# A change to a kernel

A Trainium2 kernel in raw Bass. Each change is traced through the code before it is run; then its result is given, and at the end why.

## The inputs

From the reference program:

~~~python
kernel_name = 'mk_gnn_resnorm_d4_gnn_r16_1fafc5'
~~~

The reference program's inputs, by name, type and shape:

~~~text
x: float32 [3125, 96]
src: int32 [53125]
dst: int32 [53125]
edge_attr_32: float32 [53125, 32]
L1_gnn_W1_msg: float32 [96, 96]
L1_gnn_W1_edge: float32 [32, 96]
L1_gnn_W1_root: float32 [96, 96]
L1_gnn_b1: float32 [96]
L1_gnn_W2_msg: float32 [96, 96]
L1_gnn_W2_edge: float32 [32, 96]
L1_gnn_W2_root: float32 [96, 96]
L1_gnn_b2: float32 [96]
L3_gnn_W1: float32 [96, 96]
L3_gnn_b1: float32 [96]
L3_gnn_gn_weight: float32 [96]
L3_gnn_gn_bias: float32 [96]
L3_gnn_gn_mean_scale: float32 [96]
L3_gnn_W2: float32 [96, 96]
L3_gnn_b2: float32 [96]
~~~

## The kernel

This version passes the check below. Parts that the changes do not touch are left out, as marked.

~~~python
import concourse.bass as bass
from concourse import mybir
from contextlib import ExitStack, contextmanager
F32 = mybir.dt.float32
F16 = mybir.dt.float16
BF16 = mybir.dt.bfloat16
I32 = mybir.dt.int32
ALU = mybir.AluOpType
ACT = mybir.ActivationFunctionType
X_AXIS = mybir.AxisListType.X
N, F, E = 3125, 96, 53125
P = 125
T = N // P
C = E // P
SRC_MID = N // 2
# ... lines 16 to 19 left out
W = 5
S = P // W
# ... lines 22 to 24 left out
WIN = 125
HOT = P + 1
PADS = 3 * (E + 2 * WIN) // P
BW = 4
# ... lines 29 to 35 left out
BLK = 4
BANK = 512
G = 5
GE = G * P
WEIGHTS_AT = 227808
# ... lines 41 to 44 left out
ET = 128
NE_T = 416
EP = NE_T * ET
CH = 104
GT = 4
GW = GT * ET
# ... lines 51 to 60 stand in the diff
EARLY = 2 * FROM_POOL
STATES_EARLY = 1
# ... lines 63 to 66 left out
AE = 4 * 32
HP = 80
NPREP = 50
DEEP = 3
PREP = 32 * E // (HP * NPREP)
# ... lines 72 to 74 left out
        self.eng, self.sem, self.n = eng, sem, 0
# ... lines 76 to 82 left out
    def sem(name):
        made.append(nc.alloc_semaphore(name=name))
        return made[-1]
# ... lines 86 to 88 left out
def build(nc, x, src, dst, src_cols, ea_t, w, out):
    top = ExitStack()
    with top:
        def keep(name, shape, dt):
            return top.enter_context(nc.sbuf_tensor(name, shape, dt))
        def sem(name):
            return top.enter_context(nc.semaphore(name))
        table = keep("counts", [128, T, ATW], F16)
        at = table[0:P, :, :]
        ident = keep("ident", [128, 128], F32)
        ident16 = keep("ident16", [128, 128], F16)
# ... lines 100 to 104 left out
        ends = keep("ends", [P, 3, T], F32)
# ... lines 106 to 109 left out
        src_d = nc.dram_tensor("sources", (1, EP), F16).ap()
# ... lines 111 to 114 left out
        ctx = dict(nc=nc, sem=sem, at=at, table=table, ident=ident, ident16=ident16, dinv=dinv, dinv_lo=dinv_lo, dsqrt=dsqrt,
# ... lines 116 to 119 left out
        ctx["ea_d"] = nc.dram_tensor("attr_halves", (2, 32, E), F16).ap()
# ... lines 121 to 125 left out
        xs = rows[:, :, :].bitcast(F32)[0:P, :, :]
        build_counts(ctx, src, dst, xs, x)
        with ExitStack() as st:
            hs = hop_state(ctx, st, "l0", teleports=False)
            weights = FirstWeights(ctx, "c1w", "W1_msg", "W1_root", "b1")
            stored = hops(ctx, "l0", hs, xs, 1.0, 0.0, 2, norm=xs, out=xs_d, halves=AttrHalves(ctx, st, "l0a", weights), later=True)
        convs_at = -(-nc.sbuf_base // 32) * 32
        ctx["wide"] = nc.alloc_sbuf_tensor_at("l2_wide", [P, N], F32, offset=convs_at)
        xs2 = nc.alloc_sbuf_tensor_at("x_state_back", [P, T, F], F32, offset=convs_at + BACK_AT)
# ... lines 135 to 141 stand in the diff
            result = ConvResult(ctx, "c1r", rows)
            with phase_semaphores(nc) as phase_sem:
# ... lines 144 to 153 left out
        xs = xs2
        keep("wide_and_state", [128, BACK_AT // 4 + T * F], F32)
        with ExitStack() as st:
            hs = hop_state(ctx, st, "l2")
# ... lines 158 to 167 left out
def build_counts(c, src, dst, xs, x):
    nc, at, table, ident, ident16 = c["nc"], c["at"], c["table"], c["ident"], c["ident16"]
    deg = c["deg"]
    with ExitStack() as st:
        sem = st.enter_context(phase_semaphores(nc))
        def sb(name, shape, dt=F32):
            return st.enter_context(nc.sbuf_tensor(f"b_{name}", shape, dt))
# ... lines 175 to 178 left out
        low, hot = sb("low", [WIN, 2, S, 128], F16), sb("hot", [WIN, 2, S, HOT], F16)
# ... lines 180 to 182 left out
        lane = sb("lane", [128, 128], F16)
# ... lines 184 to 188 left out
        ones = sb("ones", [P, 2], F16)
        pv, pvf, first = sb("pv", [P, 1], I32), sb("pvf", [P, 1]), sb("first", [P, 1])
# ... lines 191 to 212 left out
        off, off25, lo_key, hot_key = (sb(n, [WIN, 1]) for n in ("off", "off25", "lo_key", "hot_key"))
        low_f, hot_f = sb("low_f", [WIN, 128], F16), sb("hot_f", [WIN, P], F16)
        digit_f, tile_f = sb("digit_f", [WIN, 2 * P - W], F16), sb("tile_f", [WIN, 2 * T - 1], F16)
        loops, y, e, root = (keys_flat[:, k * 2 * T:(k + 1) * 2 * T].bitcast(F32) for k in range(4))
# ... lines 217 to 222 left out
        (s_pv, s_zero, s_ids, s_lane, s_ident, s_below, s_count, s_at_row, s_signs, s_begin, s_ch, s_pad) = (
            sem(f"b_{n}") for n in ("pv", "zero", "ids", "lane", "ident", "below", "count", "at_row", "signs", "begin", "ch", "pad"))
        s_row, s_win = ([sem(f"b_{n}{g}") for g in range(GN)] for n in ("row", "win"))
        (s_turned, s_keys, s_hot, s_pe, s_flush, s_digit, s_by_f, s_idx, s_idx_out, s_ceil, s_clear) = (
            sem(f"b_{n}") for n in ("turned", "keys", "hot", "pe", "flush", "digit", "by_f", "idx", "idx_out", "ceil", "clear"))
        s_padded, s_asked, s_srcf = (sem(f"b_{n}") for n in ("padded", "asked", "srcf"))
        (s_gate, s_step, s_load, s_hot2, s_bank2, s_added, s_tri, s_end, s_sq, s_root, s_edges, s_less) = (
            sem(f"b_{n}") for n in ("gate", "step", "load", "hot2", "bank2", "added", "tri", "end", "sq", "root", "edges", "less"))
# ... lines 231 to 546 left out
                v.tensor_scalar(c["ends"][:, 0, :], ps_misc[0:P, 0:T], 1.0, 0.0, ALU.subtract, ALU.max)
def stay_warm(pe, bank, ident16, n):
    for _ in range(n):
        pe.matmul(bank[:, 0:128], ident16[:, :], ident16[:, :], start=True, stop=True, skip_group_check=True)
def row_vector(c, name, n):
    return c["w"][name].rearrange("(o f) -> o f", o=1).to_broadcast([n, F])
def hop_state(c, st, tag, teleports=True):
    nc = c["nc"]
    def sb(name, shape, dt):
        return st.enter_context(nc.sbuf_tensor(f"{tag}_{name}", shape, dt))
# ... lines 557 to 560 left out
        wide = c["wide"]
        h.update(cf_next=sb("cf_next", [P, T], F32), cl_next=sb("cl_next", [P, T], F32),
                 wide=wide, xa=wide[:, 0:T * F].rearrange("p (t f) -> p t f", f=F),
                 clo=wide[:, T * F:(T + HB) * F].rearrange("p (b f) -> p b f", f=F))
    else:
        h.update(clo=sb("clo", [P, HB_FIRST, F], F32))
# ... lines 567 to 569 left out
        def sb(name, dt):
            return st.enter_context(c["nc"].sbuf_tensor(f"{tag}_{name}", [HP, DEEP, PREP], dt))
        self.zeros, self.weights = weights.zeros, weights
        self.s_zeros, self.s_cleared = c["sem"](f"{tag}_zeros"), c["sem"](f"{tag}_cleared")
        self.scan_v = c["scan_d"][0:EP, :].rearrange("(g p j) f -> g p (j f)", j=GT, p=ET)
        self.raw, self.hi, self.lo = sb("raw", F32), sb("hi", F16), sb("lo", F16)
        self.s_raw, self.s_put_hi, self.s_put_lo = (
            [c["sem"](f"{tag}_{n}{k}") for k in range(DEEP)] for n in ("raw", "put_hi", "put_lo"))
        self.s_hi, self.s_lo = c["sem"](f"{tag}_hi"), c["sem"](f"{tag}_lo")
# ... lines 579 to 604 left out
    def gpsimd(self, pool):
        def cast(n):
            pool.wait_ge(self.s_raw[n % DEEP], 16 * (n // DEEP) + 16)
            if n >= DEEP:
                pool.wait_ge(self.s_put_hi[n % DEEP], 16 * (n // DEEP))
            pool.tensor_copy(self.hi[:, n % DEEP, :], self.raw[:, n % DEEP, :]).then_inc(self.s_hi, 1)
        def lower(n):
            pool.wait_ge(self.s_hi, n + 1)
            if n >= DEEP:
                pool.wait_ge(self.s_put_lo[n % DEEP], 16 * (n // DEEP))
            pool.tensor_tensor(self.lo[:, n % DEEP, :], self.raw[:, n % DEEP, :], self.hi[:, n % DEEP, :],
                               ALU.subtract).then_inc(self.s_lo, 1)
        pool.memset(self.zeros[:, :], 0.0).then_inc(self.s_zeros, 1)
        cast(0)
        for n in range(NPREP):
            if n + 1 < NPREP:
                cast(n + 1)
            lower(n)
class RowNorm:
    def __init__(self, c, st, tag, xs, sq, n=G):
        self.c, self.xs, self.n = c, xs, n
        nc = c["nc"]
        self.sq = sq
        self.mean, self.var = (
            st.enter_context(nc.sbuf_tensor(f"{tag}_{k}", [P, n], F32)) for k in ("mean", "var"))
        self.s_mid, self.s_sq, self.s_var, self.s_root = (c["sem"](f"{tag}_{k}") for k in ("mid", "sq", "var", "root"))
        self.groups = 0
        self.s_scale = c["sem"](f"{tag}_scale")
# ... lines 633 to 648 left out
        last = v.tensor_tensor(self.y_lo[:, gs], y, self.c["dinv_lo"][:, gs], ALU.mult)
        return last if g == T // self.n - 1 else last.then_inc(self.s_scale, 1)
    def gpsimd(self, pool, g, s_read, s_done):
        x, y = (a[:, g * self.n:(g + 1) * self.n] for a in (self.xs, self.y))
        pool.wait_ge(s_read, g + 1)
        pool.tensor_tensor(x, x, bc(y, F), ALU.mult).then_inc(s_done, 1)
    def scalar(self, act, g):
        act.wait_ge(self.s_mid, g + 1)
        act.activation(self.sq, self.xs[:, g * self.n:(g + 1) * self.n, :], ACT.Square).then_inc(self.s_sq, 1)
        act.wait_ge(self.s_var, g + 1)
        act.activation(self.y[:, g * self.n:(g + 1) * self.n], self.var[:, :], ACT.Sqrt).then_inc(self.s_root, 1)
class TileNorm:
    def __init__(self, c, st, tag, xs, junk):
        self.xs, self.junk = xs, junk
        nc = c["nc"]
        self.total, self.less, self.sq = (st.enter_context(nc.sbuf_tensor(f"{tag}_{k}", [P, T], F32)) for k in ("total", "less", "sq"))
        self.var, self.y, self.e = (st.enter_context(nc.sbuf_tensor(f"{tag}_{k}", [P, G], F32)) for k in ("var", "y", "e"))
        self.s_x, self.s_sum, self.s_less, self.s_sq, self.s_var, self.s_root = (
            c["sem"](f"{tag}_{k}") for k in ("x", "sum", "less", "sq", "var", "root"))
# ... lines 668 to 674 left out
    def root_of(self, act, g):
        act.wait_ge(self.s_var, g + 1)
        act.activation(self.y[:, :], self.var[:, :], ACT.Sqrt).then_inc(self.s_root, 1)
# ... lines 678 to 697 left out
    nc, sem, at = c["nc"], c["sem"], c["at"]
# ... lines 699 to 703 left out
        idle = st.enter_context(nc.psum_tensor(f"{tag}_idle", [128, BANK], F32))
        s_ch, s_pre, s_prehi, s_cl, s_b = (sem(f"{tag}_{n}") for n in ("ch", "pre", "prehi", "cl", "b"))
        s_pe, s_clo, s_w, s_uf, s_hi, s_u = (sem(f"{tag}_{n}") for n in ("pe", "clo", "w", "uf", "hi", "u"))
# ... lines 707 to 739 left out
                def one(hop, t, n, last_hop):
                    if n <= banks:
                        return
                    pe.wait_ge(s_w, n)
                    for k in range(T):
                        if t == 0:
                            pe.wait_ge(s_u, n + k)
                        last = product(hop, t, k)
                    last.then_inc(s_pe, 1)
# ... lines 749 to 769 left out
                def one(hop, t, n, last_hop):
                    b = t % banks
                    act.wait_ge(s_pe, n)
                    act.wait_ge(s_w, n)
                    act.activation(clo[:, b, :], ps[0:P, b, F:2 * F], ACT.Copy, scale=cl[:, t:t + 1]).then_inc(s_clo, 1)
                    if not last_hop:
                        if xa is not None:
                            act.wait_ge(s_uf, n)
                        else:
                            act.wait_ge(s_w, n + banks)
                        act.activation(u[(hop + 1) % 2][:, t, 0:F], uf[:, t, :], ACT.Copy, scale=1.0 / LO).then_inc(s_hi, 1)
                    elif rn:
                        if t >= 1:
                            rn.total_of(act, t - 1)
                        if t >= 2:
                            rn.squares_of(act, t - 2)
                        if t >= G + 2 and t % G == 2:
                            rn.root_of(act, t // G - 1)
# ... lines 788 to 816 left out
                def one(hop, t, n, last_hop):
                    b = t % banks
                    v.wait_ge(s_clo, n)
                    v.scalar_tensor_tensor(uf[:, t, :], ps[0:P, b, 0:F], cf[:, t:t + 1], clo[:, b, :],
                                           ALU.mult, ALU.add).then_inc(s_w, 1)
                    v.wait_ge(s_w, n + banks)
                    if xa is not None:
                        v.tensor_tensor(uf[:, t, :], uf[:, t, :], xa[:, t, :], ALU.add).then_inc(s_uf, 1)
                    if not last_hop:
                        v.wait_ge(s_hi, n)
                        v.scalar_tensor_tensor(u[(hop + 1) % 2][:, t, F:2 * F], u[(hop + 1) % 2][:, t, 0:F], -LO,
                                               uf[:, t, :], ALU.mult, ALU.add).then_inc(s_u, 1)
                        return
                    if xa is not None:
                        v.wait_ge(s_uf, n)
                    if rn is None:
                        v.tensor_scalar(uf[:, t, :], uf[:, t, :], c["dsqrt"][:, t:t + 1], None, ALU.mult)
                        return
                    v.scalar_tensor_tensor(norm[:, t, :], uf[:, t, :], c["dsqrt"][:, t:t + 1], norm[:, t, :],
                                           ALU.mult, ALU.add).then_inc(rn.s_x, 1)
                    if t >= 1:
                        rn.mean_of(v, t - 1)
                    if t >= G + 1 and t % G == 1:
                        rn.var_of(v, t // G - 1)
                    if t >= G + 2 and t % G == 2:
                        rn.finish(v, ch, t // G - 1).then_inc(s_out, 1)
# ... lines 843 to 848 left out
def node_product(c, tag, xs, w1, w2=None, bias=None, hs=None, first=None, y16=None, conv=None, parked=None, head=None, weights=None):
    nc, sem, ident = c["nc"], c["sem"], c["ident"]
# ... lines 851 to 865 stand in the diff
        par = first.par if first else None
# ... lines 867 to 885 stand in the diff
            def _(sp):
                if conv:
                    for g in range(2):
                        conv.load_root(sp, g)
                    conv.stored(sp)
                if w2:
# ... lines 892 to 898 stand in the diff
                    head.sync(sp, wf)
                    yv = node_view(c["y_d"])
                    for a, b in zip(cuts, cuts[1:]):
                        sp.wait_ge(s_o, -(-b // per))
                        for ps in (slice(0, WHOLE), slice(WHOLE, P)):
                            sp.dma_start(yv[ps, a:b, :], y[ps, a:b, :]).then_inc(head.s_y, 16)
                    if parked:
                        sp.wait_ge(*parked)
# ... lines 907 to 918 stand in the diff
                    pe.wait_ge(s_c, i + 1)
                    if i >= 2:
                        pe.wait_ge(s_a, i - 1)
# ... lines 922 to 925 left out
                for i in range(NT if graph_norm else 2):
                    turn(i)
                    if graph_norm and i == 0:
                        pe.wait_ge(s_w, n_w)
                    if graph_norm and i:
                        first_product(i - 1)
# ... lines 932 to 937 stand in the diff
                for b, r in enumerate(batches):
                    while done < NT and needed_by(done, b):
# ... lines 940 to 961 stand in the diff
                        act.wait_ge(s_m, 1)
                        act.wait_ge(s_a, i + 1)
# ... lines 964 to 967 left out
                    for i, r in enumerate(turns):
                        act.wait_ge(s_y, i + 1)
                        act.activation(xt[0:F, r.start * P:r.stop * P], py[0:F, i % 2, 0:len(r) * P], ACT.Identity,
                                       bias=par[:, 3:4], accum_out=part[:, i:i + 1]).then_inc(s_a, 1)
# ... lines 972 to 984 left out
                if conv:
# ... lines 986 to 992 stand in the diff
                    for b, r in enumerate(batches):
# ... lines 994 to 1011 stand in the diff
            def _(v):
                ch = Chain(v, s_ch)
                if graph_norm:
                    total, shift, square, middle, from_shift, more = (col[:, k:k + 1] for k in (7, 8, 1, 9, 10, 11))
                    for i, r in enumerate(turns):
                        if i == 3:
# ... lines 1018 to 1024 stand in the diff
                    ch(v.scalar_tensor_tensor(col[:, 0:1], total, -1.0 / N, par[:, 2:3], ALU.mult, ALU.mult))
                    ch(v.scalar_tensor_tensor(middle, total, 1.0 / N, shift, ALU.mult, ALU.add))
# ... lines 1027 to 1036 left out
                    ch(v.tensor_tensor(col[:, 4:5], col[:, 3:4], par[:, 0:1], ALU.mult))
                    v.scalar_tensor_tensor(col[:, 5:6], col[:, 0:1], col[:, 4:5], par[:, 1:2], ALU.mult, ALU.add).then_inc(s_m, 1)
# ... lines 1039 to 1054 stand in the diff
class FirstWeights:
    def __init__(self, c, tag, w1, w2, bias):
# ... lines 1057 to 1070 stand in the diff
            return st.enter_context(c["nc"].sbuf_tensor(f"{tag}_{name}", shape, F32))
        self.c, self.names, self.vectors = c, (w, first), ("gn_weight", "gn_bias", "gn_scale", bias)
        self.wc, self.wa, self.par = sb("w", [F, F]), sb("wa", [F, F]), sb("par", [F, 4])
        self.s_w = c["sem"](f"{tag}_w")
    def sync(self, sp):
        for to, name in zip((self.wc, self.wa), self.names):
            sp.dma_start(to[:, :], self.c["w"][name]).then_inc(self.s_w, 16)
        with self.c["nc"].allow_non_contiguous_dma(reason="vectors of F values, one to a partition"):
            for i, name in enumerate(self.vectors):
                sp.dma_start(self.par[:, i:i + 1], self.c["w"][name].rearrange("(f o) -> f o", o=1)).then_inc(self.s_w, 16)
class ConvHead:
# ... lines 1082 to 1114 stand in the diff
        v.tensor_scalar(wf[:, :], wf[:, :], YS, None, ALU.mult).then_inc(self.s_wf, 1)
        v.wait_ge(self.s_wf, 1)
        v.tensor_copy(we[:, :], wf[:, :]).then_inc(self.s_we, 1)
        v.wait_ge(self.s_we, 1)
        v.tensor_tensor(we[64:AE, :], wf[64:AE, :], we[64:AE, :], ALU.subtract).then_inc(self.s_we, 1)
# ... lines 1120 to 1131 stand in the diff
        def sb(name, shape, dt):
            return st.enter_context(nc.sbuf_tensor(f"{tag}_{name}", shape, dt))
        rows = result.rows
        gat = rows[:, 0:2 * FROM_POOL, :].rearrange("p (k j) f -> p k j f", k=2)
# ... lines 1136 to 1155 stand in the diff
        s_ea, s_mk = ([sem(f"{tag}_{n}{k}") for k in range(AHEAD)] for n in ("ea", "mk"))
        s_st = [sem(f"{tag}_st{k}") for k in range(2)]
        result.s_st = s_st
        s_ch = sem(f"{tag}_ch")
        scan_v = c["scan_d"][0:EP, :].rearrange("(g p j) f -> g p j f", j=GT, p=ET)
        halves_v = ea_d.rearrange("h r e -> (h r) e")
        with nc.Block(no_gpsimd_drain=True) as block:
            @block.sync
            def _(sp):
                def load_group(i, g, width):
                    n = i * GT + g
                    k = n % AHEAD
                    sp.wait_ge(s_msg, n + 1 + GT - AHEAD)
                    for q in (0, AE // 2):
# ... lines 1170 to 1176 stand in the diff
                for i in range(N_IT):
                    if i == 2:
                        if ends:
                            sp.wait_ge(s_ends, 1)
                        sp.dma_start(need[:, :], c["deg"][P - 1:P, :].bitcast(I32)).then_inc(s_need, 16)
# ... lines 1182 to 1188 stand in the diff
            def _(pool):
                for s in (s_msg, s_scan, s_tr, s_back):
# ... lines 1191 to 1194 left out
                def room(i, j):
                    step, late = divmod(j, 3)
                    if late == 0:
                        pool.wait_ge(s_msg, (i + 1) * GT + step + 1)
                    else:
                        pool.wait_ge(s_took, (i + 1) * (NC - 1) + 2 * step + late)
# ... lines 1201 to 1206 stand in the diff
                                room(i - 2, j)
                            pool.indirect_dma_start(
# ... lines 1209 to 1228 left out
            def _(pe):
                def messages(i, g):
# ... lines 1231 to 1239 left out
                    for j in range(GT):
                        t = g * GT + j
                        to = msg[0:F, k, j * ET:(j + 1) * ET]
                        row = gat[:, i % 2, t, :] if t < FROM_POOL else taken_rows(t - FROM_POOL, 1)[:, 0, :]
# ... lines 1244 to 1275 stand in the diff
                    pe.wait_ge(s_scan, n + (GT + 1))
                    for j in range(GT):
                        last = pe.transpose(tr[0:ET, g % 2, j * F:(j + 1) * F], scanned[0:F, g % 2, j * ET:(j + 1) * ET], ident[0:F, 0:F])
                    last.then_inc(s_tr, 1)
# ... lines 1280 to 1292 stand in the diff
                    takes(i + 1, 2, 3)
                    turn_back(i, 0)
# ... lines 1295 to 1300 left out
                turn_back(last_it, 3)
            @block.vector
# ... lines 1303 to 1318 stand in the diff
                    v.wait_ge(s_mk[n % AHEAD], 16 * (n // AHEAD) + 16)
                    v.wait_ge(s_tr, n + (GT - 1))
                    v.wait_ge(s_scan, n + GT)
                    v.wait_ge(s_msg, n + (GT + 1))
                    v.tensor_tensor_scan(scanned[0:F, k, :], mk[:, n % AHEAD, :], msg[0:F, k, :],
# ... lines 1324 to 1335 stand in the diff
                    end, low, tile = (c["ends"][:, k, :] for k in range(3))
                    ch(v.tensor_scalar(tile, end, (GW - 1) / 2.0, 1.0 / GW, ALU.subtract, ALU.mult))
# ... lines 1338 to 1359 left out
            def _(act):
# ... lines 1361 to 1368 left out
                def send_back(i, g):
                    n = i * GT + g
                    act.wait_ge(s_st[g % 2], 32 * i + 16 * (g // 2) + 16)
                    act.wait_ge(s_tr, n + (GT + 1))
                    act.activation(back[:, g % 2, :], tr[0:ET, g % 2, 0:GT * F], ACT.Copy, scale=1.0 / YS).then_inc(s_back, 1)
# ... lines 1374 to 1381 stand in the diff
                evacuate(0)
                for i in range(N_IT):
# ... lines 1384 to 1392 stand in the diff
                    send_back(i, 2)
                send_back(last_it, 3)
class ConvResult:
    def __init__(self, c, tag, rows):
        self.c, self.rows, self.res, self.root, self.state = c, rows, rows[:, :, :].bitcast(F32), None, None
        self.s_maxima = [c["sem"](f"{tag}_maxima{g}") for g in range(T // G)]
        self.s_root = [c["sem"](f"{tag}_root{g}") for g in range(T // G)]
        self.s_ready = c["sem"](f"{tag}_ready")
# ... lines 1401 to 1407 left out
    def gpsimd(self, pool):
        self.stored(pool)
        for t in range(EARLY, T):
            self.gather(pool, t)
# ... lines 1412 to 1421 left out
    def vector(self, v, ch, g):
        res, root = (a[0:P, g * G:(g + 1) * G, :] for a in (self.res, self.root))
        v.wait_ge(self.s_root[g], 32)
        v.wait_ge(self.s_maxima[g], 16 * G)
        ch(v.tensor_tensor(root, root, res, ALU.add))
        ch(v.scalar_tensor_tensor(res, root, 0.01, root, ALU.mult, ALU.max))
        v.sem_inc(self.s_ready, 1)
def sixteen_and_one(c, tag, h, conv, norm, keep, teleport, count, last):
    nc, sem, at = c["nc"], c["sem"], c["at"]
# ... lines 1431 to 1434 left out
        idle = st.enter_context(nc.psum_tensor(f"{tag}_idle", [128, BANK], F32))
        s_ch, s_pre, s_prehi, s_cl, s_xa = (sem(f"{tag}_{n}") for n in ("ch", "pre", "prehi", "cl", "xa"))
        s_pe, s_clo, s_w, s_uf, s_hi, s_u, s_normed = (sem(f"{tag}_{n}") for n in ("pe", "clo", "w", "uf", "hi", "u", "normed"))
# ... lines 1438 to 1647 left out
~~~

## The check

Each version is built for the chip and then run in the instruction-level simulator with its race detector on. The run must end, and the outputs must be finite and agree with the reference within bounds. A version can fail by a data race, a semaphore race, a deadlock, NaN or inf, wrong values, a read of memory that it has not written, or a refusal by the build. The simulator fills memory that was never written with NaN and refuses most reads of bytes that still belong to an earlier tile. The race detector takes semaphore waits and drains, with what follows from them, as order. Queue order serves between TensorE's matmuls and transposes, except in the row-tile case below; on another engine it does not order a compute instruction's write after an earlier compute instruction's read, whatever the distance. It also counts as data races, when nothing orders them, two engines on one PSUM bank and 32-partition quadrant, reads included; two matmuls from different row tiles of one tiling mode into one bank and quadrant; and two Pool instructions in which different Q7 cores both read or both write the same 16 partitions, the cores being counted from each operand's start partition. A wait on an engine's compute instruction covers its earlier compute instructions. Most reads of SBUF or PSUM bytes last written under another tensor's name are refused, padding included.

## Change 1, to the kernel above

~~~diff
--- before.py
+++ after.py
@@ -51,10 +51,18 @@
 IT = 16
 N_IT = NE_T // IT
 FROM_POOL = 11
+TAKEN = IT - FROM_POOL
+NB = -(-TAKEN // 2)
 RESULTS_BEFORE = {0: (0, 1), 2: (2,), 4: (3,), 7: (4,)}
 CHUNKS = tuple(range(3 * h, 3 * h + 3) for h in range(7)) + (range(21, 25),)
 NC = len(CHUNKS)
 SLOTS = (0, 3, 6, 9)
+FIRST_SLOTS = 3
+HOT_BEHIND = {1: 0, 3: 1, 5: 2, 6: 3, 8: 4, 10: 5}
+TAKE_BEHIND = {3: 0, 5: 1, 7: 2, 8: 3, 10: 4, 12: 5}
+IN_PRODUCT = len(TAKE_BEHIND)
+BLK_W2 = 3
+XT_BLOCKS = 3
 RING = 13
 ACCS = 4
 AHEAD = 3
@@ -135,7 +143,11 @@
         with ExitStack() as s1:
             ring_hot = s1.enter_context(nc.sbuf_tensor("conv_hot", [P, RING, (IT - FROM_POOL) * ET], F16))
             ctx["hot"] = ring_hot
-            ctx["root"] = nc.alloc_sbuf_tensor_at("conv_root", [P, T, F], F32, offset=convs_at + 2 * RING * (IT - FROM_POOL) * ET - 4 * T * F)
+            ctx["scanned"] = s1.enter_context(nc.sbuf_tensor("conv_scanned", [F, 2, GW], F32))
+            ctx["back"] = s1.enter_context(nc.sbuf_tensor("conv_back", [ET, 2, GT * F], F32))
+            behind = convs_at + 2 * RING * (IT - FROM_POOL) * ET + 2 * 4 * GW + 2 * 4 * GT * F
+            ctx["root"] = nc.alloc_sbuf_tensor_at("conv_root", [P, T, F], F32, offset=behind - 4 * T * F)
+            ctx["acc"] = s1.enter_context(nc.psum_tensor("conv_taken", [128, ACCS, BANK], F32))
             head = ConvHead(ctx, s1)
             head.begin("c1h", "W1_edge")
             node_product(ctx, "c1w", xs, "W1_msg", "W1_root", "b1", y16=y, parked=stored, head=head, weights=weights)
@@ -851,15 +863,15 @@
     graph_norm = first is not None
     m = 2 * F if w2 else F
     per = 2 if w2 else G
-    turns = [range(i, min(i + BLK, T)) for i in range(0, T, BLK)]
+    blk = BLK_W2 if w2 else BLK
+    turns = [range(i, min(i + blk, T)) for i in range(0, T, blk)]
     batches = [range(i, min(i + per, T)) for i in range(0, T, per)]
     with ExitStack() as st:
         def sb(name, shape, dt=F32):
             return st.enter_context(nc.sbuf_tensor(f"{tag}_{name}", shape, dt))
-        wc = first.wc if first else weights.wc if weights else sb("w", [F, m])
-        xt = sb("xt", [F, N]) if w2 else hs["wide"][0:F, :]
+        wc = first.wc if first else weights.wc if weights else sb("w", [F + 1, m])
+        xt = sb("xt", [F + 1, XT_BLOCKS * blk * P]) if w2 else hs["wide"][0:F, :]
         y = y16 if w2 else hs["uf"]
-        b_row = weights.b_row if weights else sb("b_row", [P, F]) if w2 else None
         wf = weights.edge_w if weights else sb("edge_w", [AE, F]) if head else None
         root = c["root"] if w2 else None
         wa = first.wa if first else None
@@ -867,19 +879,26 @@
         part = sb("part", [F, 2 * len(turns)]) if graph_norm else None
         col = sb("col", [F, 12]) if graph_norm else None
         junk = hs["u"][0] if graph_norm else None
-        pt = st.enter_context(nc.psum_tensor(f"{tag}_pt", [128, 3, BANK], F32))
-        py = st.enter_context(nc.psum_tensor(f"{tag}_py", [128, 4, BANK], F32))
-        idle = st.enter_context(nc.psum_tensor(f"{tag}_idle", [128, BANK], F32))
-        s_w, s_t, s_c, s_y, s_hi, s_o, s_ch, s_n, s_m, s_a = (
-            sem(f"{tag}_{n}") for n in ("w", "t", "c", "y", "hi", "o", "ch", "n", "m", "a"))
-        s_w = first.s_w if first else weights.s_w if weights else s_w
+        pts, pys = (2, 3) if w2 else (3, 4)
+        pt = st.enter_context(nc.psum_tensor(f"{tag}_pt", [128, pts, BANK], F32))
+        py = st.enter_context(nc.psum_tensor(f"{tag}_py", [128, 2 if w2 else 4, BANK], F32))
+        idle = py[:, 1, :] if w2 else st.enter_context(nc.psum_tensor(f"{tag}_idle", [128, BANK], F32))
+        s_t, s_c, s_y, s_o, s_ch = (sem(f"{tag}_{n}") for n in ("t", "c", "y", "o", "ch"))
+        s_w = first.s_w if first else weights.s_w if weights else sem(f"{tag}_w")
+        if w2:
+            s_hi, s_ones, s_root = (sem(f"{tag}_{n}") for n in ("hi", "ones", "rooted"))
+        if graph_norm:
+            s_n, s_m, s_a = (sem(f"{tag}_{n}") for n in ("n", "m", "a"))
         n_w = 16 * (6 if first else 3)
         NT = len(turns)
+        def product_bank(b):
+            return c["acc"][:, ACCS - 1, :] if w2 and b % pys == 2 else py[:, b % pys, :]
         def of(r, width):
-            b = r.start // per
-            return py[0:P, b % 4, 0:len(r) * m].rearrange("p (t f) -> p t f", f=m)[:, :, width]
+            return product_bank(r.start // per)[0:P, 0:len(r) * m].rearrange("p (t f) -> p t f", f=m)[:, :, width]
+        def column(t):
+            return t % (XT_BLOCKS * blk) * P if w2 else t * P
         def needed_by(i, b):
-            return batches[b].stop + per > i * BLK
+            return batches[b].stop + per > i * blk
         cuts = CUTS
         with nc.Block() as block:
             @block.sync
@@ -892,7 +911,8 @@
                     if not weights:
                         sp.dma_start(wc[0:F, 0:F], c["w"][w1]).then_inc(s_w, 16)
                         sp.dma_start(wc[0:F, F:m], c["w"][w2]).then_inc(s_w, 16)
-                        sp.dma_start(b_row[:, :], row_vector(c, bias, P)).then_inc(s_w, 16)
+                        sp.dma_start(wc[F:F + 1, F:m], row_vector(c, bias, 1)).then_inc(s_w, 16)
+                    head.first_srcs(sp)
                     if conv:
                         for g in range(2, T // G):
                             conv.load_root(sp, g)
@@ -907,12 +927,12 @@
             @block.tensor
             def _(pe):
                 def turn(i):
-                    if i >= 3:
-                        pe.wait_ge(s_c, i - 2)
+                    if i >= pts:
+                        pe.wait_ge(s_c, i - pts + 1)
                     if conv:
                         pe.wait_ge(conv.s_ready, -(-turns[i].stop // G))
                     for t in turns[i]:
-                        last = pe.transpose(pt[0:F, i % 3, (t % BLK) * P:(t % BLK + 1) * P], xs[:, t, :], ident[0:P, 0:P])
+                        last = pe.transpose(pt[0:F, i % pts, (t % blk) * P:(t % blk + 1) * P], xs[:, t, :], ident[0:P, 0:P])
                     last.then_inc(s_t, 1)
                 def first_product(i):
                     r = turns[i]
@@ -932,6 +952,8 @@
                 if graph_norm:
                     first_product(NT - 1)
                 pe.wait_ge(s_w, n_w)
+                if w2:
+                    pe.wait_ge(s_ones, 2)
                 if graph_norm:
                     stay_warm(pe, idle, c["ident16"], 110)
                 done = NT if graph_norm else 2
@@ -940,22 +962,32 @@
                         turn(done)
                         done += 1
                     if graph_norm:
-                        pe.wait_ge(s_n, NT + (r.stop - 1) // BLK + 1)
+                        pe.wait_ge(s_n, NT + (r.stop - 1) // blk + 1)
                     else:
-                        pe.wait_ge(s_c, (r.stop - 1) // BLK + 1)
-                    if b >= 4:
-                        pe.wait_ge(s_o, b - 3)
+                        pe.wait_ge(s_c, (r.stop - 1) // blk + 1)
+                    if b >= pys:
+                        pe.wait_ge(s_o, b - pys + 1)
+                        if w2:
+                            pe.wait_ge(s_root, b - pys + 1)
                     for j, t in enumerate(r):
-                        last = pe.matmul(py[0:P, b % 4, j * m:(j + 1) * m], xt[:, t * P:(t + 1) * P], wc[:, :],
+                        last = pe.matmul(product_bank(b)[0:P, j * m:(j + 1) * m], xt[:, column(t):column(t) + P], wc[:, :],
                                          start=True, stop=True)
                     last.then_inc(s_y, 1)
-                stay_warm(pe, idle, c["ident16"], 16)
+                    if w2 and b in TAKE_BEHIND:
+                        h = TAKE_BEHIND[b]
+                        pe.wait_ge(s_o, CHUNKS[h][-1] // per + 1)
+                        head.take(pe, 0, h, y)
+                if not w2:
+                    stay_warm(pe, idle, c["ident16"], 16)
             @block.scalar
             def _(act):
                 def copy(i):
                     r = turns[i]
                     act.wait_ge(s_t, i + 1)
-                    act.activation(xt[0:F, r.start * P:r.stop * P], pt[0:F, i % 3, 0:len(r) * P], ACT.Copy).then_inc(s_c, 1)
+                    if i >= XT_BLOCKS:
+                        act.wait_ge(s_y, (turns[i - XT_BLOCKS].stop - 1) // per + 1)
+                    at_col = column(r.start)
+                    act.activation(xt[0:F, at_col:at_col + len(r) * P], pt[0:F, i % pts, 0:len(r) * P], ACT.Copy).then_inc(s_c, 1)
                 if graph_norm:
                     def squares(i):
                         r = turns[i]
@@ -986,7 +1018,7 @@
                     conv.stored(act)
                 if w2:
                     def park(a, z):
-                        act.wait_ge(s_o, -(-z // per))
+                        act.wait_ge(s_root, -(-z // per))
                         for ps in (slice(0, WHOLE), slice(WHOLE, P)):
                             act.dma_start(c["root_d"][ps, a:z, :], root[ps, a:z, :]).then_inc(head.s_root, 16)
                     done, left = 0, list(zip(cuts, cuts[1:]))
@@ -994,18 +1026,21 @@
                         while done < NT and needed_by(done, b):
                             copy(done)
                             done += 1
-                        if b == 3:
-                            head.scalar(act)
                         act.wait_ge(s_y, b + 1)
                         act.activation(y[:, r.start:r.stop, 0:F], of(r, slice(0, F)), ACT.Copy, scale=YS).then_inc(s_hi, 1)
+                        act.activation(root[:, r.start:r.stop, :], of(r, slice(F, m)), ACT.Copy).then_inc(s_root, 1)
                         if b >= 2 and left[0][1] <= batches[b - 2].stop:
                             park(*left.pop(0))
                     for a, z in left:
                         park(a, z)
             @block.gpsimd
             def _(pool):
-                if head:
-                    head.gpsimd(pool)
+                if w2:
+                    pool.memset(xt[F:F + 1, :], 1.0).then_inc(s_ones, 1)
+                    pool.memset(wc[F:F + 1, 0:F], 0.0).then_inc(s_ones, 1)
+                    if not conv:
+                        pool.wait_ge(s_ones, 2)
+                        head.gpsimd(pool)
                 if conv:
                     conv.gpsimd(pool)
             @block.vector
@@ -1018,7 +1053,7 @@
                             v.wait_ge(s_a, 1)
                             v.tensor_scalar(shift, part[:, 0:1], -1.0 / (BLK * P), None, ALU.mult).then_inc(s_m, 1)
                         v.wait_ge(s_t, i + 1)
-                        v.tensor_copy(xt[0:F, r.start * P:r.stop * P], pt[0:F, i % 3, 0:len(r) * P]).then_inc(s_c, 1)
+                        v.tensor_copy(xt[0:F, r.start * P:r.stop * P], pt[0:F, i % pts, 0:len(r) * P]).then_inc(s_c, 1)
                     v.wait_ge(s_w, n_w)
                     v.wait_ge(s_a, NT)
                     ch(v.reduce_sum(total, part[:, 0:NT], X_AXIS))
@@ -1039,16 +1074,14 @@
                 for b, r in enumerate(batches):
                     for group in RESULTS_BEFORE.get(b, ()) if conv else ():
                         conv.vector(v, ch, group)
-                    if w2 and b == 0:
-                        v.wait_ge(s_w, n_w)
-                    if head and b == 3:
-                        head.vector(v, wf)
                     if w2:
                         v.wait_ge(s_hi, b + 1)
                         v.scalar_tensor_tensor(y[:, r.start:r.stop, F:m], of(r, slice(0, F)), YS, y[:, r.start:r.stop, 0:F],
-                                               ALU.mult, ALU.subtract)
-                        v.tensor_tensor(root[:, r.start:r.stop, :], of(r, slice(F, m)),
-                                        b_row[:, :].unsqueeze(1).to_broadcast([P, len(r), F]), ALU.add).then_inc(s_o, 1)
+                                               ALU.mult, ALU.subtract).then_inc(s_o, 1)
+                        if b in HOT_BEHIND:
+                            head.one_hots(v, 0, HOT_BEHIND[b])
+                        if b == len(batches) - 1:
+                            head.vector(v, wf)
                     else:
                         v.wait_ge(s_y, NT + b + 1)
                         v.tensor_copy(y[:, r.start:r.stop, :], of(r, slice(0, F))).then_inc(s_o, 1)
@@ -1057,14 +1090,13 @@
         nc = c["nc"]
         self.c, self.names, self.bias = c, (w1, w2), bias
         self.zeros = nc.alloc_sbuf_tensor_at(f"{tag}_zeros", [ET, GT * F], F32, offset=WEIGHTS_AT)
-        self.wc = nc.alloc_sbuf_tensor_at(f"{tag}_w", [F, 2 * F], F32, offset=WEIGHTS_AT)
-        self.b_row = nc.alloc_sbuf_tensor_at(f"{tag}_b_row", [P, F], F32, offset=WEIGHTS_AT + 8 * F)
+        self.wc = nc.alloc_sbuf_tensor_at(f"{tag}_w", [F + 1, 2 * F], F32, offset=WEIGHTS_AT)
         self.edge_w = nc.alloc_sbuf_tensor_at(f"{tag}_edge_w", [AE, F], F32, offset=WEIGHTS_AT + 12 * F)
         self.s_w = c["sem"](f"{tag}_weights")
     def sync(self, sp):
         for k, name in enumerate(self.names):
-            sp.dma_start(self.wc[:, k * F:(k + 1) * F], self.c["w"][name]).then_inc(self.s_w, 16)
-        sp.dma_start(self.b_row[:, :], row_vector(self.c, self.bias, P)).then_inc(self.s_w, 16)
+            sp.dma_start(self.wc[0:F, k * F:(k + 1) * F], self.c["w"][name]).then_inc(self.s_w, 16)
+        sp.dma_start(self.wc[F:F + 1, F:2 * F], row_vector(self.c, self.bias, 1)).then_inc(self.s_w, 16)
 class LastWeights:
     def __init__(self, c, st, tag, w, first, bias):
         def sb(name, shape):
@@ -1082,33 +1114,76 @@
     def __init__(self, c, st):
         def sb(name, shape, dt):
             return st.enter_context(c["nc"].sbuf_tensor(f"head_{name}", shape, dt))
-        TE = (IT - FROM_POOL) * ET
-        self.c, self.TE = c, TE
-        self.we, self.lane = sb("we", [AE, F], F16), sb("lane", [P, 1], F32)
-        self.srcs, self.off = sb("srcs", [128, TE], F16), sb("offset_srcs", [P, TE], F16)
+        self.c, self.hot, self.acc = c, c["hot"], c["acc"]
+        self.we, self.ids = sb("we", [AE, F], F16), sb("ids", [P, T], F32)
+        self.srcs = sb("srcs", [128, 2, TAKEN * ET], F16)
+        self.s_ids = c["sem"]("head_ids")
     def begin(self, tag, w_edge):
         self.w_edge = w_edge
-        self.s_w, self.s_wf, self.s_we, self.s_init, self.s_srcs, self.s_off, self.s_y, self.s_root = (
-            self.c["sem"](f"{tag}_{n}") for n in ("w", "wf", "we", "init", "srcs", "off", "y", "root"))
-    def load_srcs(self, sp, i, width):
-        sp.wait_ge(self.s_off, i + 1)
+        self.s_w, self.s_wf, self.s_we, self.s_y, self.s_root, self.s_hot, self.s_took, self.s_pair = (
+            self.c["sem"](f"{tag}_{n}") for n in ("w", "wf", "we", "y", "root", "hot", "took", "pair"))
+        self.s_srcs = [self.c["sem"](f"{tag}_srcs{k}") for k in range(2)]
+    def load_srcs(self, sp, i):
+        if i >= 2:
+            sp.wait_ge(self.s_hot, (i - 1) * NC)
         at_edge = (i * IT + FROM_POOL) * ET
-        sp.dma_start(self.srcs[:, 0:width], self.c["src_d"][:, at_edge:at_edge + width]
-                     .to_broadcast([128, width])).then_inc(self.s_srcs, 16)
-    def offset_srcs(self, act, i):
-        act.wait_ge(self.s_srcs, 16 * i + 16)
-        act.activation(self.off[:, :], self.srcs[0:P, :], ACT.Identity, bias=self.lane[:, 0:1]).then_inc(self.s_off, 1)
+        width = min(TAKEN * ET, E - at_edge)
+        sp.dma_start(self.srcs[:, i % 2, 0:width], self.c["src_d"][:, at_edge:at_edge + width]
+                     .to_broadcast([128, width])).then_inc(self.s_srcs[i % 2], 16)
+    def first_srcs(self, sp):
+        for i in range(2):
+            self.load_srcs(sp, i)
     def sync(self, sp, wf):
         for k in range(4):
             sp.dma_start(wf[32 * k:32 * k + 32, :], self.c["w"][self.w_edge]).then_inc(self.s_w, 16)
-        self.load_srcs(sp, 0, self.TE)
     def gpsimd(self, pool):
-        pool.sem_inc(self.s_off, 1)
-        pool.iota(self.lane[:, :], pattern=[[0, 1]], base=0, channel_multiplier=-1,
-                  allow_small_or_imprecise_dtypes=True).then_inc(self.s_init, 1)
-    def scalar(self, act):
-        act.wait_ge(self.s_init, 1)
-        self.offset_srcs(act, 0)
+        pool.iota(self.ids[:, :], pattern=[[P, T]], base=-SRC_MID, channel_multiplier=1,
+                  allow_small_or_imprecise_dtypes=True).then_inc(self.s_ids, 1)
+    def slot(self, i, h):
+        return (h % FIRST_SLOTS * FIRST_SLOTS) if i == 0 else SLOTS[h % len(SLOTS)]
+    def one_hots(self, v, i, h):
+        if i == 0 and h == 0:
+            v.wait_ge(self.s_ids, 1)
+        v.wait_ge(self.s_srcs[i % 2], 16 * (i // 2) + 16)
+        if i == 0:
+            if h >= FIRST_SLOTS:
+                v.wait_ge(self.s_took, h - FIRST_SLOTS + 1)
+        elif h >= len(SLOTS):
+            v.wait_ge(self.s_took, i * (NC - 1) + h - len(SLOTS) + 1)
+        elif i == 1 and h == 0:
+            v.wait_ge(self.s_took, NC - 1)
+        elif i > 1 and h < len(SLOTS) - 1:
+            v.wait_ge(self.s_took, (i - 1) * (NC - 1) + h + len(SLOTS) + 1)
+        else:
+            v.wait_ge(self.s_pair, i * NB)
+        for k, t in enumerate(CHUNKS[h]):
+            last = v.tensor_scalar(self.hot[:, self.slot(i, h) + k, :], self.srcs[0:P, i % 2, :], self.ids[:, t:t + 1], None, ALU.is_equal)
+        last.then_inc(self.s_hot, 1)
+    def take(self, pe, i, h, y, s_evac=None):
+        pe.wait_ge(self.s_hot, i * NC + h + 1)
+        chunk, slot = CHUNKS[h], self.slot(i, h)
+        def one(k, j):
+            t = chunk[k]
+            return pe.matmul(self.acc[:, (NB * i + j // 2) % ACCS, j % 2 * (2 * F):(j % 2 + 1) * (2 * F)],
+                             self.hot[:, slot + k, j * ET:(j + 1) * ET], y[:, t, :],
+                             start=(t == 0 and j % 2 == 0), stop=(t == T - 1), skip_group_check=True)
+        if 0 < h < NC - 1:
+            for k in range(len(chunk)):
+                for j in range(TAKEN):
+                    last = one(k, j)
+        else:
+            for b in range(NB):
+                if h == 0 and b == 0 and i >= 2:
+                    pe.wait_ge(s_evac, NB * (i - 1))
+                if h == 0 and b > 0 and i >= 1:
+                    pe.wait_ge(s_evac, NB * (i - 1) + b)
+                for j in range(2 * b, min(2 * b + 2, TAKEN)):
+                    for k in range(len(chunk)):
+                        last = one(k, j)
+                if h == NC - 1:
+                    last.then_inc(self.s_pair, 1)
+        if h < NC - 1:
+            last.then_inc(self.s_took, 1)
     def vector(self, v, wf):
         we = self.we
         v.wait_ge(self.s_w, 64)
@@ -1120,12 +1195,8 @@
 def edge_conv(c, tag, y, result, head, sem, ends=False):
     nc, ident, ident16, ea_d = c["nc"], c["ident"], c["ident16"], c["ea_d"]
     idx_all = c["idx_all"]
-    TAKEN = IT - FROM_POOL
-    TE = TAKEN * ET
-    NB = -(-TAKEN // 2)
     last_it = N_IT - 1
     LEFT = E - (EP - GW)
-    LEFT_TAKEN = E - (EP - TE)
     by_dma = [list(range(g * GT, min(g * GT + GT, FROM_POOL))) for g in range(-(-FROM_POOL // GT))]
     from_dma = [min(GT, max(0, FROM_POOL - g * GT)) for g in range(GT)]
     with ExitStack() as st:
@@ -1136,20 +1207,17 @@
         def taken_rows(j, n):
             k = (j // 2 * 2) % 4
             return tak[:, j - 2:j - 2 + n, :] if k else rows[:, 2 * FROM_POOL + j - j // 4 * 2:2 * FROM_POOL + j - j // 4 * 2 + n, :]
-        hot = c["hot"]
-        scanned = sb("scanned", [F, 2, GW], F32)
-        back = sb("back", [ET, 2, GT * F], F32)
+        scanned, back = c["scanned"], c["back"]
         attr = sb("attr", [AE, AHEAD, GW], F16)
         mk = sb("mask", [F, AHEAD, GW], BF16)
         tak = sb("evacuated", [ET, 2, 2 * F], F16)
-        need = sb("need", [1, T], I32)
-        we, off = head.we, head.off
+        need = c["ends"][0:1, 1, :].bitcast(I32)
+        we, acc = head.we, c["acc"]
         msg = st.enter_context(nc.psum_tensor(f"{tag}_msg", [128, 2, BANK], F32))
-        acc = st.enter_context(nc.psum_tensor(f"{tag}_taken", [128, ACCS, BANK], F32))
         tr = st.enter_context(nc.psum_tensor(f"{tag}_tr", [128, 2, BANK], F32))
-        s_zero, s_msg, s_scan, s_tr, s_back, s_hot, s_took, s_pair, s_evac = (
-            sem(f"{tag}_{n}") for n in ("zero", "msg", "scan", "tr", "back", "hot", "took", "pair", "evac"))
-        s_off = head.s_off
+        s_zero, s_msg, s_scan, s_tr, s_back, s_evac = (
+            sem(f"{tag}_{n}") for n in ("zero", "msg", "scan", "tr", "back", "evac"))
+        s_took, s_pair = head.s_took, head.s_pair
         s_gat = [[sem(f"{tag}_gat{k}_{g}") for g in range(len(by_dma))] for k in range(2)]
         none = rows[0:1, 2 * FROM_POOL, :].bitcast(F32) if ends else None
         s_none, s_ends, s_need, s_gate = (sem(f"{tag}_{n}") for n in ("none", "ends", "need", "gate"))
@@ -1170,7 +1238,6 @@
                         sp.dma_start(attr[q:q + AE // 2, k, 0:width], halves_v[:, n * GW:n * GW + width]).then_inc(s_ea[k], 16)
                     sp.wait_ge(s_scan, n + 1 + GT - AHEAD)
                     sp.dma_start(mk[:, k, 0:width], c["mask_d"][:, n * GW:n * GW + width].to_broadcast([F, width])).then_inc(s_mk[k], 16)
-                head.load_srcs(sp, 1, TE)
                 if ends:
                     sp.wait_ge(s_none, 1)
                     sp.dma_start(c["scan_d"][EP:EP + 1, :], none).then_inc(s_none, 16)
@@ -1182,7 +1249,7 @@
                     for g in range(GT):
                         load_group(i, g, LEFT if i == last_it and g == GT - 1 else GW)
                         if g == 1 and i + 2 < N_IT:
-                            head.load_srcs(sp, i + 2, LEFT_TAKEN if i + 2 == last_it else TE)
+                            head.load_srcs(sp, i + 2)
                 sp.wait_ge(s_pair, NB * N_IT)
                 result.early(sp)
             @block.gpsimd
@@ -1201,6 +1268,8 @@
                 for i in range(N_IT):
                     for g, tiles in enumerate(by_dma):
                         for j in tiles:
+                            if i == 1:
+                                room(0, j)
                             if i >= 2:
                                 if j % GT == 0:
                                     pool.wait_ge(s_msg, (i - 1) * GT + g + 1)
@@ -1244,32 +1313,6 @@
                         pe.matmul(to, row[:, 0:F], ident16[:, :], start=False, stop=False)
                         last = pe.matmul(to, row[:, F:2 * F], ident16[:, :], start=False, stop=(j == GT - 1))
                     last.then_inc(s_msg, 1)
-                def take(i, h):
-                    pe.wait_ge(s_hot, i * NC + h + 1)
-                    chunk = CHUNKS[h]
-                    slot = SLOTS[h % len(SLOTS)]
-                    def one(k, j):
-                        t = chunk[k]
-                        return pe.matmul(acc[:, (NB * i + j // 2) % ACCS, j % 2 * (2 * F):(j % 2 + 1) * (2 * F)],
-                                         hot[:, slot + k, j * ET:(j + 1) * ET], y[:, t, :],
-                                         start=(t == 0 and j % 2 == 0), stop=(t == T - 1), skip_group_check=True)
-                    if 0 < h < NC - 1:
-                        for k in range(len(chunk)):
-                            for j in range(TAKEN):
-                                last = one(k, j)
-                    else:
-                        for b in range(NB):
-                            if h == 0 and b == 0 and i >= 2:
-                                pe.wait_ge(s_evac, NB * (i - 1))
-                            if h == 0 and b > 0 and i >= 1:
-                                pe.wait_ge(s_evac, NB * (i - 1) + b)
-                            for j in range(2 * b, min(2 * b + 2, TAKEN)):
-                                for k in range(len(chunk)):
-                                    last = one(k, j)
-                            if h == NC - 1:
-                                last.then_inc(s_pair, 1)
-                    if h < NC - 1:
-                        last.then_inc(s_took, 1)
                 def turn_back(i, g):
                     n = i * GT + g
                     pe.wait_ge(s_back, n + (GT - 1))
@@ -1280,13 +1323,16 @@
                 def takes(i, *chunks):
                     if i < N_IT:
                         for h in chunks:
-                            take(i, h)
+                            head.take(pe, i, h, y, s_evac)
                 pe.wait_ge(head.s_we, 2)
                 stay_warm(pe, tr[:, 0, :], ident16, 12)
-                takes(0, *range(NC))
+                takes(0, *range(IN_PRODUCT, NC))
                 for i in range(N_IT):
+                    if i == 0:
+                        takes(1, 0, 1)
                     messages(i, 0)
-                    takes(i + 1, 0, 1)
+                    if i:
+                        takes(i + 1, 0, 1)
                     if i:
                         turn_back(i - 1, 3)
                     messages(i, 1)
@@ -1303,16 +1349,7 @@
             def _(v):
                 def one_hots(i, *chunks):
                     for h in chunks if i < N_IT else ():
-                        v.wait_ge(s_off, i + 2)
-                        if h >= len(SLOTS):
-                            v.wait_ge(s_took, i * (NC - 1) + h - len(SLOTS) + 1)
-                        elif i and h < len(SLOTS) - 1:
-                            v.wait_ge(s_took, (i - 1) * (NC - 1) + h + len(SLOTS) + 1)
-                        elif i:
-                            v.wait_ge(s_pair, i * NB)
-                        for k, t in enumerate(CHUNKS[h]):
-                            last = v.tensor_scalar(hot[:, SLOTS[h % len(SLOTS)] + k, :], off[:, :], float(t * P - SRC_MID), None, ALU.is_equal)
-                        last.then_inc(s_hot, 1)
+                        head.one_hots(v, i, h)
                 def scan(i, g):
                     n = i * GT + g
                     k = g % 2
@@ -1324,12 +1361,12 @@
                                          scanned[0:F, 1 - k, GW - 1:GW], ALU.add, ALU.max).then_inc(s_scan, 1)
                 if ends:
                     v.memset(none, 0.0).then_inc(s_none, 1)
-                one_hots(0, 0)
+                one_hots(0, *range(IN_PRODUCT, NC))
+                one_hots(1, 0, 1)
                 v.wait_ge(head.s_root, N_STORED)
-                one_hots(0, *range(1, NC))
                 v.memset(scanned[0:F, 1, GW - 1:GW], 0.0).then_inc(s_zero, 1)
                 v.wait_ge(s_zero, 1)
-                one_hots(1, 0, 1, 2, 3)
+                one_hots(1, 2, 3)
                 if ends:
                     ch = Chain(v, s_ch)
                     ch(v.memset(c["end_idx"][:, :], 0))
@@ -1374,8 +1411,6 @@
                     act.wait_ge(s_back, n + (GT + 1))
                     act.dma_start(scan_v[n, :, :, :],
                                   back[:, g % 2, :].rearrange("p (j f) -> p j f", f=F)).then_inc(s_st[g % 2], 16)
-                act.wait_ge(s_hot, NC)
-                head.offset_srcs(act, 1)
                 act.wait_ge(head.s_root, N_STORED)
                 if ends:
                     act.wait_ge(s_none, 17)
@@ -1384,9 +1419,6 @@
                     if i:
                         send_back(i - 1, 3)
                     send_back(i, 0)
-                    if i + 2 < N_IT:
-                        act.wait_ge(s_hot, (i + 2) * NC)
-                        head.offset_srcs(act, i + 2)
                     send_back(i, 1)
                     if i < last_it:
                         evacuate(i + 1)
~~~

### Trace

1. Hunks, in order.
- Constants: `TAKEN`=5, `NB`=3, `FIRST_SLOTS`=3, `HOT_BEHIND`, `TAKE_BEHIND`, `IN_PRODUCT`=6, `BLK_W2`=3, `XT_BLOCKS`=3.
- `build`: `scanned`, `back` and PSUM `acc` move to `s1`; `root` moves up.
- `node_product` setup: bias becomes row F of `wc`; `xt` a 3-block ring with a ones row; `pt` 2 banks, `py` 2, third product bank `acc[:, 3]`; new `s_ones`, `s_root`.
- SP: bias DMA, `first_srcs`.
- PE: `pts`, `pys` waits, `head.take(pe, 0, h, y)`.
- ACT: ring wait on `s_y`; new `root` copy; `park` waits `s_root`.
- Pool: two memsets, iota once.
- DVE: `root` add removed; `one_hots` and `head.vector` inserted.
- `FirstWeights`: `wc` gets F+1 rows.
- `ConvHead`: `ids`, double `srcs`, `one_hots`, `take`.
- `edge_conv`: `need` aliases `ends`; `room(0, j)`; reordered takes; offset work removed.

2. Space. PSUM in the product: `acc` 4 + `pt` 2 + `py` 2 = 8 banks. In `edge_conv`: 4 + `msg` 2 + `tr` 2 = 8. `idle` is `py[:, 1, :]` when w2. `xt` shrinks from 12500 to 4500 bytes; the SBUF total cannot be formed. `acc` lives in `s1`; the graph-norm product needs 3+4+1 banks, and where it is called is left out.

3. `root` overlay. Hot is 2·13·640 = 16640 bytes, scanned 4096, back 3072, so `behind` = convs_at+23808, and `root` (9600) spans 14208..23808. A hot slot is 1280 bytes; 14208/1280 = 11.1, so `root` covers slots 11, 12, `scanned`, `back`. For i=0 `slot` gives 0, 3, 6; h=6 uses 0..2; h=7 (`range(21, 25)`) uses 3..6. `one_hots(1, 0, 1)` uses 0..5. `one_hots(1, 2, 3)` reaches 9..11 only after `v.wait_ge(head.s_root, N_STORED)`, and so does the `scanned` memset; ACT waits the same before `back`. In conv 2's product the `load_root` DMAs into `conv_root` also stay above slot 8. The overlay is respected.

4. Slot reuse, with `s_took` counting h=0..6 per trip and `s_pair` counting h=7. (0,3) waits `s_took`≥1, take(0,0), slot 0. (0,6) waits 4, take(0,3), slot 0. (0,7) waits 5, take(0,4) on 3..5; slot 6 was read by take(0,5), which ran in the product block. The block is `nc.Block()` of an earlier phase, and (0,7) is the only write affected. (1,0) waits `NC - 1`=7, take(0,6). (1,1) and (1,2) fall to `s_pair`≥3, take(0,7) on 3..6. (1,3) also `s_pair`≥3. (2,0) waits 7+0+5=12, take(1,4), slot 0. (1,7) on 9..12 waits 7+4=11, take(1,3). Counts hold.

5. The ACT/DVE pair on the product bank. Before, ACT read the bank once (`s_hi`), then DVE read it twice. Now:
- ACT: `activation(y[...0:F], of(r, slice(0, F)), ...).then_inc(s_hi, 1)`
- ACT: `activation(root[...], of(r, slice(F, m)), ACT.Copy).then_inc(s_root, 1)`
- DVE: `v.wait_ge(s_hi, b + 1)`, then `scalar_tensor_tensor(y[... F:m], of(r, slice(0, F)), ...)`.

For b=0 both `of` views are `py[0:125, 0, 0:384]`, bank 0, all four quadrants. `s_hi` reaches 1 when the first activation completes. DVE then starts its read of bank 0, and ACT's second activation reads bank 0 too. Is DVE ordered after the `root` copy? Its wait covers the first activation and earlier ones only; DVE never waits on the local `s_root`. Is the `root` copy ordered after DVE? ACT waits only `s_y` b+1, which for b=0 carries no `s_o` wait. No line orders the two in either direction. The Trainium skill, "PSUM — Partial Sum Buffer", states that a ScalarE read with a VectorE read on one bank and quadrant collides, even at disjoint columns, and the check counts this pair as a data race. It occurs at batch 0 and at every batch up to 12.

6. PE into product banks. Batch b≥3 waits `s_o` b−2 and `s_root` b−2, both readers of bank b%3; b=5 reuses `acc[:, 3]` after both finished b=2. take(0,h) writes `acc` banks 0..2, apart from bank 3. take(1,0) writes banks 3, 0, 1 in the next block, with `s_evac` 1 and 2 guarding the last two.

7. `xt` ring. 9 turns, 13 batches. copy(3) overwrites columns of tiles 0..2 and waits `s_y`≥(3−1)//2+1=2. It is issued at b=3 (8+2>9), after batch 1. copy(8) waits (18−1)//2+1=9, issued when stop+2>24, b=11. turn(2) is issued at b=2 and waits `s_c`≥1. Batch 1 needs `s_c`≥2; copy(1) is issued at b=0 since 4>3. No cycle. Whether the graph-norm path reaches the changed `copy` stands in left-out lines.

8. Takes in the product. b=3: h=0 waits `s_o`≥2 for tiles 0..2, and `s_hot`≥1 from DVE after b=1. b=8: h=3, tile 11, `s_o`≥6, hot after b=6, which waits `s_took`≥1 from b=3. b=12: h=5, tile 17, `s_o`≥9; hot after b=10 waits `s_took`≥3 from b=7. `s_o` covers the high halves through `s_hi`. Every wait points backwards. For i=0 the `s_evac=None` waits are skipped.

9. Ones row and bias. `xt[96:97]` and `wc[96:97, 0:F]` start at partition 96, a quadrant start, both on one Q7 core counted from the start partition. The two Pool writes are to different tensors; PE waits `s_ones`≥2. The bias DMA writes `wc[96, F:2F]`, disjoint, and `n_w` stays 48. `wc` overlays `zeros`, last used in an earlier phase. The iota follows `pool.wait_ge(s_ones, 2)`.

10. One-hots. `ids[p, t]` = t·125 + p − 1562; old test was srcs − p = t·125 − 1562, the same. Values within ±1562 are exact in fp16. `s_ids` is raised once and persists for conv 2. `srcs` load i waits `s_hot`≥(i−1)·8, the end of trip i−2. Last width: 53125 − 411·128 = 517; the tail holds trip 23's data under the same name. In conv 2 `first_srcs` follows `conv.stored(sp)`.

11. `need` is written over `ends[0:1, 1, :]` at i=2, after `s_ends` when `ends`; the readers of `need` and any later use of `ends` are left out. `room(0, j)` waits on `s_msg` and `s_took` values, and `takes(1, 0, 1)` now precedes `messages(0, 0)`; the remaining PE order is partly left out.

12. Weighing. The unordered ACT and DVE reads of one bank in step 5 are printed, hold on every schedule, and arise at batch 0 of the first product, ahead of everything in `edge_conv`. A build refusal for space cannot be shown from the printed lines. The forecast is a data race on the product's PSUM bank.

Verdict before the run: it fails with a data race (chance of passing: 6 in 100).

### Result

The version failed with a data race.

~~~text
PsumBankConflict: PSUM bank conflict (core 0): DVE READ(c1w_py) and the earlier Activation READ(c1w_py) both use PSUM bank 6, partitions 0-31, and nothing orders them: the earlier instruction is Activation instruction #319 and engine DVE is only synchronized with Activation instructions through #318.
Prior Instruction I-5097 : ACT Activation out=[dt.float32@conv_root_4867_set:[[2400, 125], [1, 192]]] in=[dt.float32@c1w_py_set+96:[[1024, 125], [192, 2], [1, 96]], 0, 1, 0] func=ActivationFunctionType.Copy  update:S[c1w_rooted]++1
Current Instruction I-5178 : DVE TensorScalarPtr wait:S[c1w_hi]>=1 out=[dt.float16@rows16_set+96:[[4800, 125], [192, 2], [1, 96]]] in=[dt.float32@c1w_py_set:[[1024, 125], [192, 2], [1, 96]], 16, dt.float16@rows16_set:[[4800, 125], [192, 2], [1, 96]]] op0=AluOpType.mult reverse0=False op1=AluOpType.subtract reverse1=False apply_transpose=False is_tensor_scalar_addr=False is_scalar_tensor_tensor=True is_tensor_tensor_scan=False negate_second_output=False  update:S[c1w_o]++1
~~~

## Trying a fix

Step 5 found this fault: DVE I-5178 waits for `c1w_hi` at 1, which covers Activation only through #318, while the `root` copy, #319 (I-5097), still reads bank 6. Issuing that copy ahead of the `s_hi` activation makes the existing wait cover both reads.

~~~diff
--- before.py
+++ after.py
@@ -1028,6 +1028,6 @@
                             done += 1
                         act.wait_ge(s_y, b + 1)
+                        act.activation(root[:, r.start:r.stop, :], of(r, slice(F, m)), ACT.Copy).then_inc(s_root, 1)
                         act.activation(y[:, r.start:r.stop, 0:F], of(r, slice(0, F)), ACT.Copy, scale=YS).then_inc(s_hi, 1)
-                        act.activation(root[:, r.start:r.stop, :], of(r, slice(F, m)), ACT.Copy).then_inc(s_root, 1)
                         if b >= 2 and left[0][1] <= batches[b - 2].stop:
                             park(*left.pop(0))
~~~

With the swap `s_hi` at b+1 follows both ACT reads of the bank, in both products and in every batch, so the DVE read comes last. PE reuses a bank only after `s_o`, hence after all three reads. No count, space or wait changes, and no cycle arises. The remaining risk is a second fault in `edge_conv`, such as the `need` overlay on `ends` or the `room(0, j)` waits, whose left-out lines cannot be traced. Chance of passing: 77 in 100.

The patched version passed the check.

The pass bears out the cause, and the swap cures the fault: `s_hi` now rises after both ACT reads. What it gives up is DVE reading the bank before the `root` copy has ended, which would need another wait to be safe. PE's wait on `s_root` is now covered by the one on `s_o` and is kept. Letting DVE wait for `s_root` at `b + 1` would order the two reads as well; that was not run. The patched version was not run on a chip.

## Why change 1 failed

The rule comes from the check and from the Trainium skill, "PSUM — Partial Sum Buffer": two engines may not access one bank and quadrant unordered, reads at disjoint columns included. In the original kernel `s_hi` covered ACT's only read, and DVE formed `root` itself.

A chip can meet the fault too: the page reports `PSUM_COLLISION`, status 1004 and reads that mostly return wrong data when such accesses overlap (not run for this kernel).

The trace in hindsight. Step 5 decided it: it named the two reads, batch 0 and the missing wait. Its bank 0 is the index in `py`, not the bank that the message counts.

Steps 2 and 11 left points open on left-out lines, and so did step 7 for the graph-norm path. Step 3's remark on `load_root` also rested on unseen lines, and step 4's case of slot 6 on the block boundary. The simulator ran, so the build accepted the space. The patched version keeps the overlay, the `xt` ring, `need` and `room(0, j)`, so the check objects to none of them; on a chip they were not run. The trace named no second fault.

To carry over. When a PSUM evacuation moves to another engine, list every access to that bank and quadrant and check that each cross-engine pair is ordered, in either direction, by a wait that covers the earlier access. A wait on an instruction issued before that access does not cover it. Disjoint columns of one bank and quadrant give no protection.
